# A change to a kernel

A Trainium2 kernel in Tile for eight cores. Each change is traced through the code before it is run; then its result is given, and at the end why.

## The inputs

From the reference program:

~~~python
kernel_name = 'mk_flamingo_gated_d1_seqx_r8_244991'
~~~

The reference program's inputs, by name, type and shape, before any split over the cores:

~~~text
x: bfloat16 [2, 512, 128]
ctx_768: bfloat16 [2, 154, 96]
g_xattn: bfloat16 [1]
g_ffn: bfloat16 [1]
L0_xattn_Wq: bfloat16 [128, 128]
L0_xattn_bq: bfloat16 [128]
L0_xattn_Wk: bfloat16 [96, 128]
L0_xattn_bk: bfloat16 [128]
L0_xattn_Wv: bfloat16 [96, 128]
L0_xattn_bv: bfloat16 [128]
L0_xattn_Wo: bfloat16 [128, 128]
L0_xattn_bo: bfloat16 [128]
L0_ffn_gate_w: bfloat16 [128, 8]
L0_ffn_w1: bfloat16 [8, 128, 512]
L0_ffn_b1: bfloat16 [8, 512]
L0_ffn_w2: bfloat16 [8, 512, 128]
L0_ffn_b2: bfloat16 [8, 128]
~~~

## The kernel

This version passes the check below.

~~~python
from concourse import mybir
BF = mybir.dt.bfloat16
F16 = mybir.dt.float16
F32 = mybir.dt.float32
AF = mybir.ActivationFunctionType
OP = mybir.AluOpType
AX = mybir.AxisListType
ET = mybir.EngineType
def input_shard_spec():
    return {
        "x": ("core_a", ("core_b", "hbm"), None),
        "ctx_768": ("core_a", None, None),
    }
def kernel(tc, ins, outs):
    nc = tc.nc
    out = outs[0]
    pe, dve, act, pool, sp = nc.tensor, nc.vector, nc.scalar, nc.gpsimd, nc.sync
    with tc.sbuf_pool(name="sb", bufs=1) as sb, tc.psum_pool(name="ps", bufs=1) as ps:
        def S(shape, dt, name):
            return sb.tile(shape, dt, name=name)
        def P(shape, dt, name, bank):
            return ps.tile(shape, dt, name=name, offset=bank * 2048)
        ident = S([128, 128], BF, "ident")
        onesb = S([128, 128], BF, "onesb")
        cmat = S([128, 128], BF, "cmat")
        x_s = S([128, 128], BF, "x_s")
        c_s = S([77, 192], BF, "c_s")
        wk = S([97, 128], BF, "wk")
        wv = S([97, 128], BF, "wv")
        wq = S([128, 128], BF, "wq")
        wo = S([128, 128], BF, "wo")
        bq = S([128, 128], BF, "bq")
        tie = S([128, 8], BF, "tie")
        bo = S([128, 1], BF, "bo")
        gw = S([128, 8], BF, "gw")
        g2 = S([128, 2], BF, "g2")
        w1 = S([128, 8, 512], BF, "w1")
        w2 = S([128, 8, 4, 128], BF, "w2")
        b1z = S([128, 512], BF, "b1z")
        b2z = S([128, 128], BF, "b2z")
        eps = S([128, 1], F32, "eps")
        cT = S([97, 256], BF, "cT")
        Vm = S([128, 4, 160], F16, "Vm")
        Vr = S([128, 4, 32], F16, "Vr")
        OM = S([128, 160], F16, "OM")
        OR = S([128, 32], F16, "OR")
        ohP = S([128, 4, 32], F16, "ohP")
        mask = S([128, 4], F32, "mask")
        mr = S([128, 4], F32, "mr")
        mrd = S([128, 32], F32, "mrd")
        mh = S([128, 16], F32, "mh")
        w1_d = ins["L0_ffn_w1"].rearrange("e d h -> d e h")
        w2_d = ins["L0_ffn_w2"].rearrange("e (p c) d -> p e (c d)", c=4)
        Km = [S([128, 128], F16, f"Km{j}") for j in range(4)]
        Pm = [S([128, 4, 128], BF, f"Pm{j}") for j in range(5)]
        sc = float(8 ** -0.5)
        M = S([128, 264], F16, "M")
        KR = S([128, 16, 32], F16, "KR")
        with tc.manual_schedule(engines={ET.PE, ET.Activation, ET.DVE, ET.Pool, ET.SP}):
            act.preload_act_table_set("natural_log_exp_and_others")
            dve.memset(onesb[:], 1.0)
            dve.memset(bq[:], 0.0)
            sp.dma_start(out=x_s[:], in_=ins["x"][0, :, :])
            sp.dma_start(out=wq[:], in_=ins["L0_xattn_Wq"][:, :])
            sp.dma_start(out=c_s[:], in_=ins["ctx_768"][0, :, :].rearrange("(p t) d -> p (t d)", t=2))
            sp.dma_start(out=wk[0:96, :], in_=ins["L0_xattn_Wk"][:, :])
            sp.dma_start(out=wk[96:97, :], in_=ins["L0_xattn_bk"][:].unsqueeze(0))
            sp.dma_start(out=g2[:, 0:1], in_=ins["g_xattn"][:].unsqueeze(0).to_broadcast([128, 1]))
            sp.dma_start(out=g2[:, 1:2], in_=ins["g_ffn"][:].unsqueeze(0).to_broadcast([128, 1]))
            sp.dma_start(out=wv[0:96, :], in_=ins["L0_xattn_Wv"][:, :])
            sp.dma_start(out=wo[:], in_=ins["L0_xattn_Wo"][:, :])
            pool.affine_select(ident[:], onesb[:], pattern=[[-1, 128]], compare_op=OP.is_equal, fill=0.0, base=0, channel_multiplier=1)
            pool.dma_start(out=bq[0:1, :], in_=ins["L0_xattn_bq"][:].unsqueeze(0))
            pool.dma_start(out=wv[96:97, :], in_=ins["L0_xattn_bv"][:].unsqueeze(0))
            pool.memset(b1z[:], -1e30)
            pool.dma_start(out=gw[:], in_=ins["L0_ffn_gate_w"][:, :])
            pool.dma_start(out=bo[:], in_=ins["L0_xattn_bo"][:].unsqueeze(1))
            for g in range(4):
                (sp, pool)[g % 2].dma_start(out=b1z[34 * g : 34 * g + 2, :], in_=ins["L0_ffn_b1"][2 * g : 2 * g + 2, :])
            pool.memset(OR[:], 0.0)
            for g in range(4):
                pool.memset(OR[32 * g : 32 * g + 26, 8 * g : 8 * g + 8], 1.0)
            for e in range(8):
                pool.memset(tie[:, e : e + 1], -e * 2.0**-31)
            pool.memset(b2z[:], 0.0)
            pool.dma_start(out=b2z[0:8, :], in_=ins["L0_ffn_b2"][:, :])
            pool.memset(ohP[:], 0.0)
            for i in range(2):
                e = slice(4 * i, 4 * i + 4)
                sp.dma_start(out=w1[:, e, :], in_=w1_d[:, e, :])
                sp.dma_start(out=w2[:, e, :, :].rearrange("p e c d -> p e (c d)"), in_=w2_d[:, e, :])
            dve.memset(eps[:], 1e-5)
            dve.memset(cT[:], 0.0)
            dve.memset(cT[96:97, 0:128], 1.0)
            dve.memset(cT[96:97, 128:256].rearrange("p (g k) -> p g k", g=4)[:, :, 0:26], 1.0)
            dve.memset(Vm[:], 0.0)
            dve.memset(OM[:], 0.0)
            dve.memset(OM[:].rearrange("p (j f) -> p j f", f=40)[:, :, 0:8], 1.0)
            dve.tensor_reduce(mask[:], ident[:].rearrange("p (q j d) -> p j q d", q=4, j=4), AX.XY, OP.add)
            dve.tensor_reduce(mh[:], ident[:].rearrange("p (h d) -> p h d", h=16), AX.X, OP.add)
            dve.tensor_reduce(mr[:], ident[:].rearrange("p (r k) -> p r k", r=4), AX.X, OP.add)
            dve.tensor_copy(mrd[:].rearrange("p (r d) -> p r d", r=4), mr[:].unsqueeze(2).to_broadcast([128, 4, 8]))
            act.activation(cmat[:], ident[:], AF.Copy, bias=-1.0 / 128)
            act.activation(M[:, 0:128], ident[:], AF.Copy, bias=-1.0 / 128)
            act.activation(M[:, 136:264], ident[:], AF.Copy)
            def dummy(k, t):
                for _ in range(k):
                    pe.matmul(t, lhsT=onesb[:], rhs=onesb[:])
            def dummy_cols(k, t):
                for _ in range(k):
                    for q in range(4):
                        pe.matmul(t[32 * q : 32 * q + 32, :], lhsT=onesb[:, 0:32], rhs=onesb[:], skip_group_check=True)
            p_R = P([128, 4, 128], F32, "p_R", 4)
            p_d = p_R[:, 0, :]
            dummy(16, p_d)
            p_xT = P([128, 128], BF, "p_xT", 0)
            pe.transpose(p_xT[:], x_s[:], ident[:])
            st1 = S([128, 6], F32, "st1")
            ag1 = S([128, 2], F32, "ag1")
            dve.bn_stats(st1[:], x_s[:])
            dve.bn_aggr(ag1[:], st1[:])
            xT = S([128, 128], BF, "xT")
            act.activation(xT[:], p_xT[:], AF.Copy)
            p_cs = P([128, 128], F32, "p_cs", 3)
            dummy(2, p_d)
            pe.matmul(p_cs[:], lhsT=onesb[:], rhs=wq[:])
            ln1 = S([128, 1], F32, "ln1")
            rs1 = S([128, 1], F32, "rs1")
            act.activation(ln1[:], ag1[:, 1:2], AF.Ln, bias=eps[:])
            csm = S([128, 128], F32, "csm")
            dve.tensor_tensor(csm[:], p_cs[:], ag1[:, 0:1].to_broadcast([128, 128]), OP.mult)
            act.activation(rs1[:], ln1[:], AF.Exp, scale=-0.5)
            p_XW = P([128, 128], F32, "p_XW", 2)
            dummy(1, p_d)
            pe.matmul(p_XW[:], lhsT=xT[:], rhs=wq[:])
            p_cT = P([96, 160], BF, "p_cT", 1)
            pe.transpose(p_cT[:, 0:77], c_s[:, 0:96], ident[0:77, 0:77])
            pe.transpose(p_cT[:, 80:157], c_s[:, 96:192], ident[0:77, 0:77])
            XW = S([128, 128], F16, "XW")
            dve.tensor_tensor(XW[:], p_XW[:], csm[:], OP.subtract)
            dg1 = S([128, 128], F16, "dg1")
            dve.tensor_scalar(dg1[:], ident[:], rs1[:], None, OP.mult)
            ga = S([128, 2], F32, "ga")
            gsn = S([128, 2], F32, "gsn")
            gt = S([128, 2], F32, "gt")
            ge = S([128, 2], F32, "ge")
            gd = S([128, 2], F32, "gd")
            gr = S([128, 2], F32, "gr")
            gn = S([128, 2], F32, "gn")
            cTv = p_cT[:].rearrange("p (t k) -> p t k", t=2)
            act.activation(cT[0:96, 0:128].rearrange("p (t k) -> p t k", t=2), cTv[:, :, 0:64], AF.Copy)
            act.activation(
                cT[0:96, 128:256].rearrange("p (g k) -> p g k", g=4)[:, :, 0:26].rearrange("p g (t k) -> p g t k", t=2),
                cTv[:, :, 64:77].unsqueeze(1).to_broadcast([96, 4, 2, 13]),
                AF.Copy,
            )
            p_Q = P([128, 128], F32, "p_Q", 5)
            p_K = P([128, 160], F32, "p_K", 7)
            p_V = P([128, 256], F32, "p_V", 6)
            dummy(5, p_d)
            pe.matmul(p_K[:, 0:128], lhsT=wk[:], rhs=cT[:, 0:128], skip_group_check=True)
            pe.matmul(p_K[:, 128:160], lhsT=wk[:], rhs=cT[:, 128:160], skip_group_check=True)
            pe.matmul(p_Q[:], lhsT=bq[:], rhs=onesb[:], start=True, stop=False)
            pe.matmul(p_Q[:], lhsT=XW[:], rhs=dg1[:], start=False, stop=True)
            QT = S([128, 128], F16, "QT")
            act.activation(QT[:], p_Q[:], AF.Copy)
            def keys(j):
                dve.scalar_tensor_tensor(Km[j][:], p_K[:, 0:128], 1.0, mask[:, j : j + 1].to_broadcast([128, 128]), OP.mult, OP.mult)
            keys(0)
            keys(1)
            dve.scalar_tensor_tensor(ga[:], g2[:], -1.0, g2[:], OP.mult, OP.max)
            dve.tensor_scalar(gsn[:], g2[:], 0.0, 2.0, OP.is_ge, OP.mult)
            act.activation(ge[:], ga[:], AF.Exp, scale=-2.0)
            p_S = P([128, 4, 512], F32, "p_S", 0)
            def scores(j0):
                for j in (j0, j0 + 1):
                    for q in range(4):
                        s = slice(32 * q, 32 * q + 32)
                        pe.matmul(p_S[:, q, 128 * j : 128 * j + 128], lhsT=Km[j][s, 0:128], rhs=QT[s, :])
            p_Z = P([128, 128], F32, "p_Z", 6)
            def exp(j):
                if j < 4:
                    act.activation(Pm[j][:], p_S[:, :, 128 * j : 128 * j + 128], AF.Exp, scale=sc)
                else:
                    act.activation(Pm[4][:], p_R[:], AF.Exp, scale=sc)
            def values(j):
                if j < 4:
                    kw = dict(start=j == 0, stop=j == 3, skip_group_check=True)
                    for q in range(4):
                        s = slice(32 * q, 32 * q + 32)
                        pe.matmul(p_Z[s, :], lhsT=OM[:, 32 * j : 32 * j + 32], rhs=Pm[j][:, q, :], **kw)
                    for q in range(4):
                        s = slice(32 * q, 32 * q + 32)
                        pe.matmul(p_O[s, :], lhsT=Vm[:, q, 32 * j : 32 * j + 32], rhs=Pm[j][:, q, :], **kw)
                else:
                    kw = dict(start=False, stop=False, skip_group_check=True)
                    for c in range(4):
                        s = slice(32 * c, 32 * c + 32)
                        pe.matmul(p_Z[s, :], lhsT=OR[:], rhs=Pm[4][:, c, :], **kw)
                    for c in range(4):
                        s = slice(32 * c, 32 * c + 32)
                        pe.matmul(p_O[s, :], lhsT=Vr[:, c, :], rhs=Pm[4][:, c, :], **kw)
            woT = S([128, 128], BF, "woT")
            WoM = S([128, 264], F16, "WoM")
            bog = S([128, 128], F16, "bog")
            Mlo = S([128, 8], BF, "Mlo")
            WoMlo = S([128, 8], BF, "WoMlo")
            dummy(3, p_d)
            scores(0)
            pe.matmul(p_V[:, 0:128], lhsT=cT[:, 0:128], rhs=wv[:], skip_group_check=True)
            pe.matmul(p_V[:, 128:256], lhsT=cT[:, 128:256], rhs=wv[:], skip_group_check=True)
            dummy(5, p_Q[:])
            exp(0)
            dve.scalar_tensor_tensor(
                KR[:],
                p_K[:, 128:160].unsqueeze(1).to_broadcast([128, 16, 32]),
                1.0,
                mh[:].unsqueeze(2).to_broadcast([128, 16, 32]),
                OP.mult,
                OP.mult,
            )
            keys(2)
            keys(3)
            dve.tensor_copy(
                Vm[:].rearrange("p q (j f) -> p q j f", f=40)[:, :, :, 0:8],
                p_V[:, 0:128].rearrange("p (q j d) -> p q j d", q=4, j=4),
            )
            dve.scalar_tensor_tensor(
                Vr[:],
                p_V[:, 128:256].rearrange("p (c f) -> p c f", c=4),
                1.0,
                mrd[:].unsqueeze(1).to_broadcast([128, 4, 32]),
                OP.mult,
                OP.mult,
            )
            for c in range(4):
                pe.matmul(p_R[:, c, :], lhsT=KR[:, 4 * c : 4 * c + 4, :], rhs=QT[:])
            exp(1)
            p_oT = P([128, 136], F32, "p_oT", 7)
            pe.matmul(p_oT[:, 0:128], lhsT=wo[:], rhs=ident[:], skip_group_check=True)
            pe.matmul(p_oT[:, 128:136], lhsT=cmat[:], rhs=gw[:], skip_group_check=True)
            dummy(5, p_Q[:])
            scores(2)
            p_O = P([128, 128], F32, "p_O", 5)
            values(0)
            exp(4)
            exp(2)
            dve.tensor_copy(woT[:], p_oT[:, 0:128])
            dve.tensor_scalar(M[:, 128:136], p_oT[:, 128:136], 0.5, None, OP.mult)
            dve.tensor_scalar(gd[:], ge[:], 1.0, None, OP.add)
            dve.tensor_scalar(gn[:], ge[:], -1.0, 1.0, OP.mult, OP.add)
            dve.scalar_tensor_tensor(Mlo[:], p_oT[:, 128:136], 0.5, M[:, 128:136], OP.mult, OP.subtract)
            dve.reciprocal(gr[:], gd[:])
            dve.scalar_tensor_tensor(gn[:], gsn[:], -1.0, gn[:], OP.add, OP.mult)
            dve.tensor_tensor(gt[:], gn[:], gr[:], OP.mult)
            dve.scalar_tensor_tensor(bog[:], bo[:].to_broadcast([128, 128]), 1.0, gt[:, 0:1].to_broadcast([128, 128]), OP.mult, OP.mult)
            values(1)
            values(4)
            p_wm = P([128, 264], F32, "p_wm", 7)
            pe.matmul(p_wm[:], lhsT=woT[:], rhs=M[:], start=True, stop=False, skip_group_check=True)
            pe.matmul(p_wm[:, 128:136], lhsT=woT[:], rhs=Mlo[:], start=False, stop=True, skip_group_check=True)
            dve.tensor_scalar(WoM[:], p_wm[:], gt[:, 0:1], None, OP.mult)
            dve.scalar_tensor_tensor(WoMlo[:], p_wm[:, 128:136], gt[:, 0:1], WoM[:, 128:136], OP.mult, OP.subtract)
            exp(3)
            values(2)
            dummy_cols(4, p_R[:, 0, :])
            values(3)
            p_C = P([128, 128], F32, "p_C", 7)
            p_X = P([128, 136], F32, "p_X", 4)
            kw = dict(start=False, stop=False, skip_group_check=True)
            for t, c in ((p_C, slice(0, 128)), (p_X, slice(128, 264))):
                pe.matmul(t[:], lhsT=xT[:], rhs=M[:, c], start=True, stop=False, skip_group_check=True)
                pe.matmul(t[:], lhsT=bog[:], rhs=M[:, c], **kw)
            pe.matmul(p_X[:, 0:8], lhsT=xT[:], rhs=Mlo[:], **kw)
            pe.matmul(p_X[:, 0:8], lhsT=onesb[:], rhs=tie[:], **kw)
            pe.matmul(p_X[:, 0:8], lhsT=bog[:], rhs=Mlo[:], **kw)
            p_CT = P([128, 128], F32, "p_CT", 0)
            pe.matmul(p_CT[:], lhsT=M[:, 0:128], rhs=xT[:], start=True, stop=False)
            pe.matmul(p_CT[:], lhsT=M[:, 0:128], rhs=bog[:], start=False, stop=False)
            p_h = [P([128, 4, 128], F32, f"p_h{i}", i) for i in range(1, 4)]
            p_d = p_h[2][:, 0, :]
            lnZ = S([128, 128], F32, "lnZ")
            rZ = S([128, 128], F32, "rZ")
            oT = S([128, 128], F16, "oT")
            act.activation(lnZ[:], p_Z[:], AF.Ln)
            act.activation(rZ[:], lnZ[:], AF.Exp, scale=-1.0)
            dve.tensor_tensor(oT[:], p_O[:], rZ[:], OP.mult)
            dummy(4, p_d)
            pe.matmul(p_C[:], lhsT=oT[:], rhs=WoM[:, 0:128], start=False, stop=True, skip_group_check=True)
            pe.matmul(p_X[:], lhsT=oT[:], rhs=WoM[:, 128:264], **kw)
            pe.matmul(p_X[:, 0:8], lhsT=oT[:], rhs=WoMlo[:], start=False, stop=True, skip_group_check=True)
            pe.matmul(p_CT[:], lhsT=WoM[:, 0:128], rhs=oT[:], start=False, stop=True)
            dummy(9, p_d)
            sq = S([128, 128], F32, "sq")
            ssq = S([128, 1], F32, "ssq")
            ln2 = S([128, 1], F32, "ln2")
            rs2 = S([128, 1], F32, "rs2")
            rs2h = S([128, 1], F16, "rs2h")
            dmA = [S([128, 128], BF, f"dmA{t}") for t in range(2)]
            mx = S([128, 1], F32, "mx")
            mx2 = S([128, 2], F32, "mx2")
            mA = S([128, 2], F32, "mA")
            x1T = S([128, 128], F16, "x1T")
            ohT = S([128, 128], F16, "ohT")
            xnT = [S([128, 128], F16, f"xnT{t}") for t in range(2)]
            act.activation(sq[:], p_C[:], AF.Square, accum_out=ssq[:])
            dve.tensor_reduce(mx[:], p_X[:, 0:8], AX.X, OP.max)
            dve.tensor_reduce(mx2[:], p_X[:, 0:8].rearrange("p (i t) -> p t i", t=2), AX.X, OP.max)
            dve.tensor_tensor(mA[:], mx2[:], mx[:].to_broadcast([128, 2]), OP.is_equal)
            dve.tensor_tensor(
                ohP[:, :, 0:8],
                p_X[:, 0:8].unsqueeze(1).to_broadcast([128, 4, 8]),
                mx[:].unsqueeze(2).to_broadcast([128, 4, 8]),
                OP.is_equal,
            )
            for t in range(2):
                (dve, pool)[t].tensor_tensor(dmA[t][:], ident[:], mA[:, t : t + 1].to_broadcast([128, 128]), OP.mult)
            p_oh = P([128, 128], F32, "p_oh", 6)
            pe.matmul(p_oh[:], lhsT=ohP[:].rearrange("p g e -> p (g e)"), rhs=ident[:])
            dve.tensor_copy(ohT[:], p_oh[:])
            act.activation(ln2[:], ssq[:], AF.Ln, scale=1.0 / 128, bias=eps[:])
            act.activation(x1T[:], p_CT[:], AF.Copy)
            act.activation(rs2h[:], ln2[:], AF.Exp, scale=-0.5)
            p_h.insert(0, P([128, 4, 128], F32, "p_h0", 0))
            act.preload_act_table_set("gelu_and_others")
            p_n = [P([128, 128], F32, f"p_n{t}", (5, 7)[t]) for t in range(2)]
            for t in range(2):
                pe.matmul(p_n[t][:], lhsT=rs2h[:].to_broadcast([128, 128]), rhs=dmA[t][:])
            for t in range(2):
                dve.tensor_tensor(xnT[t][:], p_n[t][:], x1T[:], OP.mult)
            b1v = b1z[:].rearrange("p (m c) -> p m c", c=4)
            for c in range(4):
                for i in range(4):
                    s = slice(32 * i, 32 * i + 8)
                    pe.matmul(p_h[i][:, c, :], lhsT=b1v[s, :, c], rhs=ohT[s, :], start=c == 0, stop=False, skip_group_check=True)
            td = S([128, 8], F32, "td")
            tr = S([128, 8], F32, "tr")
            te = S([128, 8], F32, "te")
            ts = S([128, 1], F32, "ts")
            tw = S([128, 1], F32, "tw")
            sg = S([128, 1], F32, "sg")
            gAB = S([128, 2], F32, "gAB")
            x1r = S([128, 128], F32, "x1r")
            dve.tensor_copy(x1r[:], p_X[:, 8:136])
            hx = S([128, 1], F32, "hx")
            th = S([128, 8], F32, "th")
            dve.tensor_copy(rs2[:], rs2h[:])
            dve.scalar_tensor_tensor(hx[:], mx[:], -1.0, rs2[:], OP.mult, OP.mult)
            def router():
                act.activation(th[:], p_X[:, 0:8], AF.Tanh, scale=rs2[:], bias=hx[:])
                dve.tensor_scalar(td[:], th[:], -1.0, 1.0, OP.mult, OP.add)
                dve.reciprocal(tr[:], td[:])
                dve.scalar_tensor_tensor(te[:], th[:], 1.0, tr[:], OP.add, OP.mult)
                dve.tensor_reduce(ts[:], te[:], AX.X, OP.add)
                dve.reciprocal(tw[:], ts[:])
                dve.tensor_tensor(sg[:], tw[:], gt[:, 1:2], OP.mult)
                dve.tensor_scalar(gAB[:], mA[:], sg[:], None, OP.mult)
            p_B = P([128, 128], F32, "p_B", 7)
            base = S([128, 128], F32, "base")
            h = []
            for i in range(4):
                for t in range(2):
                    w1v = w1[:, 2 * i + t, :].rearrange("p (m c) -> p m c", c=4)
                    for c in range(4):
                        pe.matmul(p_h[i][:, c, :], lhsT=w1v[:, :, c], rhs=xnT[t][:], start=False, stop=t == 1 and c == 3, skip_group_check=True)
                hi = S([128, 4, 128], BF, f"h{i}")
                act.activation(hi[:], p_h[i][:], AF.Gelu)
                h.append(hi)
                if i == 0:
                    router()
            pe.matmul(p_B[:], lhsT=ohT[:], rhs=b2z[:])
            dve.scalar_tensor_tensor(base[:], p_B[:], sg[:], x1r[:], OP.mult, OP.add)
            p_Y = [P([128, 128], F32, f"p_Y{t}", (5, 6)[t]) for t in range(2)]
            for i, t in ((0, 0), (0, 1), (1, 0), (1, 1), (2, 0), (3, 0), (2, 1), (3, 1)):
                for c in range(4):
                    pe.matmul(p_Y[t][:], lhsT=h[i][:, c, :], rhs=w2[:, 2 * i + t, c, :], start=i == 0 and c == 0, stop=i == 3 and c == 3)
            accA = S([128, 128], F32, "accA")
            acc = S([128, 128], BF, "mine")
            dve.scalar_tensor_tensor(accA[:], p_Y[0][:], gAB[:, 0:1], base[:], OP.mult, OP.add)
            dve.scalar_tensor_tensor(acc[:], p_Y[1][:], gAB[:, 1:2], accA[:], OP.mult, OP.add)
        every = S([128, 1024], BF, "every")
        with tc.collective(replica_groups=[list(range(8))], shared_outs=[every[:]], sems=1) as cc:
            (recv,) = cc.sems
            cc.remote_dma_broadcast_einops(every[:], acc[:], remote_sem=recv, repeat="R (p f) d -> S (R p) (f d)", sizes={"f": 8})
            cc.wait_inc(recv, 16, acquire=[every[:]])
        nc.sync.dma_start(out=out[:, :, :].flatten().rearrange("(p f) -> p f", p=128), in_=every[:])
~~~

## The check

Each version is built for the chip and then run in the instruction-level simulator with its race detector on. The run must end, and the outputs must be finite and agree with the reference within bounds. A version can fail by a data race, a semaphore race, a deadlock, NaN or inf, wrong values, a read of memory that it has not written, or a refusal by the build. The simulator fills memory that was never written with NaN and refuses most reads of bytes that still belong to an earlier tile. Tile gives a tile its slot at its first write; tiles of one tag take their slots in the order in which the code first writes them, while other ready work may be reordered; a deadlock over slots is found when the kernel is built.

## Change 1, to the kernel above

~~~diff
--- before.py
+++ after.py
@@ -49,6 +49,12 @@
         mr = S([128, 4], F32, "mr")
         mrd = S([128, 32], F32, "mrd")
         mh = S([128, 16], F32, "mh")
+        mhb = S([128, 32], BF, "mhb")
+        sq2 = S([128, 2, 160], BF, "sq2")
+        kc = S([128, 160], F16, "kc")
+        n2 = S([32, 2], F32, "n2")
+        bad = S([128, 1], BF, "bad")
+        fl = S([1, 1], mybir.dt.int32, "fl")
         w1_d = ins["L0_ffn_w1"].rearrange("e d h -> d e h")
         w2_d = ins["L0_ffn_w2"].rearrange("e (p c) d -> p e (c d)", c=4)
         Km = [S([128, 128], F16, f"Km{j}") for j in range(4)]
@@ -83,6 +89,9 @@
             for e in range(8):
                 pool.memset(tie[:, e : e + 1], -e * 2.0**-31)
             pool.memset(b2z[:], 0.0)
+            pool.memset(mhb[:], 0.0)
+            pool.memset(sq2[:, 1, 128:160], 0.0)
+            pool.memset(bad[:], 0.0)
             pool.dma_start(out=b2z[0:8, :], in_=ins["L0_ffn_b2"][:, :])
             pool.memset(ohP[:], 0.0)
             for i in range(2):
@@ -97,9 +106,6 @@
             dve.memset(OM[:], 0.0)
             dve.memset(OM[:].rearrange("p (j f) -> p j f", f=40)[:, :, 0:8], 1.0)
             dve.tensor_reduce(mask[:], ident[:].rearrange("p (q j d) -> p j q d", q=4, j=4), AX.XY, OP.add)
-            dve.tensor_reduce(mh[:], ident[:].rearrange("p (h d) -> p h d", h=16), AX.X, OP.add)
-            dve.tensor_reduce(mr[:], ident[:].rearrange("p (r k) -> p r k", r=4), AX.X, OP.add)
-            dve.tensor_copy(mrd[:].rearrange("p (r d) -> p r d", r=4), mr[:].unsqueeze(2).to_broadcast([128, 4, 8]))
             act.activation(cmat[:], ident[:], AF.Copy, bias=-1.0 / 128)
             act.activation(M[:, 0:128], ident[:], AF.Copy, bias=-1.0 / 128)
             act.activation(M[:, 136:264], ident[:], AF.Copy)
@@ -119,6 +125,7 @@
             ag1 = S([128, 2], F32, "ag1")
             dve.bn_stats(st1[:], x_s[:])
             dve.bn_aggr(ag1[:], st1[:])
+            dve.tensor_reduce(mh[:], ident[:].rearrange("p (h d) -> p h d", h=16), AX.X, OP.add)
             xT = S([128, 128], BF, "xT")
             act.activation(xT[:], p_xT[:], AF.Copy)
             p_cs = P([128, 128], F32, "p_cs", 3)
@@ -129,6 +136,7 @@
             act.activation(ln1[:], ag1[:, 1:2], AF.Ln, bias=eps[:])
             csm = S([128, 128], F32, "csm")
             dve.tensor_tensor(csm[:], p_cs[:], ag1[:, 0:1].to_broadcast([128, 128]), OP.mult)
+            dve.tensor_reduce(mr[:], ident[:].rearrange("p (r k) -> p r k", r=4), AX.X, OP.add)
             act.activation(rs1[:], ln1[:], AF.Exp, scale=-0.5)
             p_XW = P([128, 128], F32, "p_XW", 2)
             dummy(1, p_d)
@@ -140,6 +148,8 @@
             dve.tensor_tensor(XW[:], p_XW[:], csm[:], OP.subtract)
             dg1 = S([128, 128], F16, "dg1")
             dve.tensor_scalar(dg1[:], ident[:], rs1[:], None, OP.mult)
+            dve.tensor_copy(mrd[:].rearrange("p (r d) -> p r d", r=4), mr[:].unsqueeze(2).to_broadcast([128, 4, 8]))
+            dve.tensor_copy(mhb[:, 0:16], mh[:])
             ga = S([128, 2], F32, "ga")
             gsn = S([128, 2], F32, "gsn")
             gt = S([128, 2], F32, "gt")
@@ -211,6 +221,11 @@
             pe.matmul(p_V[:, 128:256], lhsT=cT[:, 128:256], rhs=wv[:], skip_group_check=True)
             dummy(5, p_Q[:])
             exp(0)
+            dve.tensor_copy(kc[:], p_K[:])
+            for j in (2, 3):
+                pool.tensor_tensor(Km[j][:], kc[:, 0:128], mask[:, j : j + 1].to_broadcast([128, 128]), OP.mult)
+            pool.tensor_tensor(sq2[:, 0, :], kc[:], kc[:], OP.mult)
+            pool.tensor_tensor(sq2[:, 1, 0:128], QT[:], QT[:], OP.mult)
             dve.scalar_tensor_tensor(
                 KR[:],
                 p_K[:, 128:160].unsqueeze(1).to_broadcast([128, 16, 32]),
@@ -219,8 +234,6 @@
                 OP.mult,
                 OP.mult,
             )
-            keys(2)
-            keys(3)
             dve.tensor_copy(
                 Vm[:].rearrange("p q (j f) -> p q j f", f=40)[:, :, :, 0:8],
                 p_V[:, 0:128].rearrange("p (q j d) -> p q j d", q=4, j=4),
@@ -253,9 +266,13 @@
             dve.reciprocal(gr[:], gd[:])
             dve.scalar_tensor_tensor(gn[:], gsn[:], -1.0, gn[:], OP.add, OP.mult)
             dve.tensor_tensor(gt[:], gn[:], gr[:], OP.mult)
-            dve.scalar_tensor_tensor(bog[:], bo[:].to_broadcast([128, 128]), 1.0, gt[:, 0:1].to_broadcast([128, 128]), OP.mult, OP.mult)
             values(1)
+            pool.tensor_tensor(bog[:], bo[:].to_broadcast([128, 128]), gt[:, 0:1].to_broadcast([128, 128]), OP.mult)
             values(4)
+            p_n2 = P([32, 320], F32, "p_n2", 4)
+            pe.matmul(p_n2[:], lhsT=mhb[:], rhs=sq2[:].rearrange("p t k -> p (t k)"))
+            dve.tensor_reduce(n2[:], p_n2[:].rearrange("p (t k) -> p t k", t=2), AX.X, OP.max)
+            pool.tensor_scalar(bad[0:32, :], n2[:, 0:1], n2[:, 1:2], 0.001, OP.mult, OP.is_ge)
             p_wm = P([128, 264], F32, "p_wm", 7)
             pe.matmul(p_wm[:], lhsT=woT[:], rhs=M[:], start=True, stop=False, skip_group_check=True)
             pe.matmul(p_wm[:, 128:136], lhsT=woT[:], rhs=Mlo[:], start=False, stop=True, skip_group_check=True)
@@ -263,8 +280,10 @@
             dve.scalar_tensor_tensor(WoMlo[:], p_wm[:, 128:136], gt[:, 0:1], WoM[:, 128:136], OP.mult, OP.subtract)
             exp(3)
             values(2)
-            dummy_cols(4, p_R[:, 0, :])
             values(3)
+            p_f = P([128, 1], F32, "p_f", 1)
+            pe.matmul(p_f[:], lhsT=onesb[:], rhs=bad[:])
+            dve.tensor_copy(fl[:], p_f[0:1, :])
             p_C = P([128, 128], F32, "p_C", 7)
             p_X = P([128, 136], F32, "p_X", 4)
             kw = dict(start=False, stop=False, skip_group_check=True)
@@ -277,8 +296,7 @@
             p_CT = P([128, 128], F32, "p_CT", 0)
             pe.matmul(p_CT[:], lhsT=M[:, 0:128], rhs=xT[:], start=True, stop=False)
             pe.matmul(p_CT[:], lhsT=M[:, 0:128], rhs=bog[:], start=False, stop=False)
-            p_h = [P([128, 4, 128], F32, f"p_h{i}", i) for i in range(1, 4)]
-            p_d = p_h[2][:, 0, :]
+            p_d = P([128, 128], F32, "p_dd", 3)[:]
             lnZ = S([128, 128], F32, "lnZ")
             rZ = S([128, 128], F32, "rZ")
             oT = S([128, 128], F16, "oT")
@@ -286,6 +304,52 @@
             act.activation(rZ[:], lnZ[:], AF.Exp, scale=-1.0)
             dve.tensor_tensor(oT[:], p_O[:], rZ[:], OP.mult)
             dummy(4, p_d)
+            lim = 10000.0 / sc
+            def guarded():
+                ma = S([128, 4], F32, "ma")
+                mb = S([128, 4], F32, "mb")
+                sK = S([128, 512], F32, "sK")
+                rK = S([128, 128], F32, "rK")
+                mq = S([128, 4, 32], BF, "mq")
+                Of = S([128, 128], F32, "Of")
+                Zl = S([128, 128], F32, "Zl")
+                Zr = S([128, 128], F32, "Zr")
+                for q in range(4):
+                    s = slice(32 * q, 32 * q + 32)
+                    p_a = P([128, 512], F32, f"p_a{q}", 1)
+                    p_b = P([128, 512], F32, f"p_b{q}", 2)
+                    p_c = P([128, 384], F32, f"p_c{q}", 3)
+                    for j in range(4):
+                        c = slice(128 * j, 128 * j + 128)
+                        pe.matmul(p_a[:, c], lhsT=Km[j][s, :], rhs=QT[s, :], skip_group_check=True)
+                        pe.matmul(p_b[:, c], lhsT=QT[s, :], rhs=Km[j][s, :], skip_group_check=True)
+                    kr = KR[:, 4 * q : 4 * q + 4, :]
+                    pe.matmul(p_c[:, 0:128], lhsT=QT[:], rhs=kr, skip_group_check=True)
+                    pe.matmul(p_c[:, 128:256], lhsT=kr, rhs=QT[:], skip_group_check=True)
+                    dve.tensor_reduce(ma[:], p_b[:].rearrange("p (j k) -> p j k", j=4), AX.X, OP.max)
+                    dve.tensor_reduce(mb[:], p_c[:, 0:128].rearrange("p (j k) -> p j k", j=4)[:, :, 0:26], AX.X, OP.max)
+                    dve.tensor_scalar(sK[:], p_a[:], lim, -lim, OP.min, OP.max)
+                    dve.tensor_scalar(rK[:], p_c[:, 128:256], lim, -lim, OP.min, OP.max)
+                    dve.tensor_tensor(ma[:], ma[:], mb[:], OP.max)
+                    dve.tensor_scalar(mq[:], ma[:].unsqueeze(2).to_broadcast([128, 4, 32]), lim, -lim, OP.min, OP.max)
+                    for j in range(4):
+                        pe.matmul(p_b[:, 128 * j : 128 * j + 128], lhsT=mq[:, j, 0:1].to_broadcast([128, 128]), rhs=ident[:], skip_group_check=True)
+                    pe.matmul(p_c[:, 256:384], lhsT=mq[:].rearrange("p j k -> p (j k)"), rhs=ident[:], skip_group_check=True)
+                    for a, m in ((sK[:], p_b[:]), (rK[:], p_c[:, 256:384])):
+                        dve.tensor_tensor(a, a, m, OP.subtract)
+                        dve.tensor_scalar(a, a, 100.0, None, OP.min)
+                    for j in range(4):
+                        act.activation(Pm[j][:, q, :], sK[:, 128 * j : 128 * j + 128], AF.Exp, scale=sc)
+                    act.activation(Pm[4][:, q, :], rK[:], AF.Exp, scale=sc)
+                for j in (0, 4, 1, 2, 3):
+                    values(j)
+                act.activation(Zl[:], p_Z[:], AF.Ln)
+                act.activation(Zr[:], Zl[:], AF.Exp, scale=-1.0)
+                act.activation(Of[:], p_O[:], AF.Copy)
+                pool.tensor_tensor(oT[:], Of[:], Zr[:], OP.mult)
+            flag = nc.values_load(fl[0:1, 0:1], engines=[ET.PE, ET.Activation, ET.DVE, ET.Pool], skip_runtime_bounds_check_because="only compared with zero")
+            with tc.If(flag != 0, preferred_fallthrough_block=False):
+                guarded()
             pe.matmul(p_C[:], lhsT=oT[:], rhs=WoM[:, 0:128], start=False, stop=True, skip_group_check=True)
             pe.matmul(p_X[:], lhsT=oT[:], rhs=WoM[:, 128:264], **kw)
             pe.matmul(p_X[:, 0:8], lhsT=oT[:], rhs=WoMlo[:], start=False, stop=True, skip_group_check=True)
@@ -321,7 +385,7 @@
             act.activation(ln2[:], ssq[:], AF.Ln, scale=1.0 / 128, bias=eps[:])
             act.activation(x1T[:], p_CT[:], AF.Copy)
             act.activation(rs2h[:], ln2[:], AF.Exp, scale=-0.5)
-            p_h.insert(0, P([128, 4, 128], F32, "p_h0", 0))
+            p_h = [P([128, 4, 128], F32, f"p_h{i}", i) for i in range(4)]
             act.preload_act_table_set("gelu_and_others")
             p_n = [P([128, 128], F32, f"p_n{t}", (5, 7)[t]) for t in range(2)]
             for t in range(2):
~~~

### Trace

1. The hunks in order.
 - New SBUF tiles `mhb`, `sq2`, `kc`, `n2`, `bad`, `fl`.
 - Three new `pool.memset` calls on `mhb`, `sq2[:, 1, 128:160]` and `bad`.
 - The `mh`, `mr` and `mrd` computations move later on DVE.
 - `mhb[:, 0:16]` is filled from `mh`.
 - `kc` is copied from `p_K` (bank 7). Km2, Km3 and the squares go to Pool, and `keys(2)` and `keys(3)` go.
 - `bog` moves from DVE to Pool.
 - `p_n2` [32, 320] in bank 4 feeds `n2` and `bad`.
 - `dummy_cols(4, p_R[:, 0, :])` goes. `p_f` in bank 1 feeds `fl`.
 - `p_d` becomes a new tile `p_dd` in bank 3 in place of `p_h[2]`.
 - `guarded()` sits under `tc.If`, with `p_a{q}`, `p_b{q}`, `p_c{q}` in banks 1, 2, 3.
 - All four `p_h` tiles are made after the branch.

2. Space. The added SBUF per partition is about 64 + 640 + 320 + 8 + 2 + 4 bytes outside the branch. Inside it `sK` takes 2048, `rK`, `Of`, `Zl`, `Zr` 512 each, `mq` 256. That is some 5.5 KB beside `w1` and `w2` at 8 KiB each, far below the limit.

3. Are the moved masks written before use? `mh` is reduced after `bn_aggr`, `mr` after `csm`, `mrd` and `mhb` after `dg1`. The first reader of `mh` is `KR`, of `mrd` is `Vr`, both later on DVE; `mhb` is first read by the `p_n2` matmul. All 32 columns of `mhb` are covered by the memset. Order holds.

4. Pool's new operands. `pool.tensor_tensor(Km[j][:], kc[:, 0:128], mask...)` reads SBUF only; `kc` exists because GpSimd cannot reach PSUM. `sq2[:, 0, :]` covers 160 columns, `sq2[:, 1, 0:128]` plus the zeroed 32 covers the rest, so the moving operand of 320 is wholly written. `bog` reads `bo` and `gt`, both SBUF. `scores(2)` reads Km2 and Km3 after the Pool writes through Tile's dependencies. No illegal operand appears.

5. Does `p_n2` clash with `p_R` in bank 4? It occupies 320 × 4 = 1280 bytes. `p_R` is last read by `exp(4)`, before `values(4)`, and the one later writer of `p_R`, `dummy_cols`, is removed. `p_X` follows in bank 4 after `n2` is read. The lifetimes p_R, p_n2, p_X are disjoint.

6. Is the branch taken? `bad` is max|k|² · max|q|² ≥ 0.001 per head. Zero columns 16 to 31 give 0. The limit is low for layer-normalised queries, so the flag is probably nonzero. The branch must be valid at build in either case.

7. Branch values. For q = 0, `p_a[:, c]` is keys by queries and `p_b` is queries by keys, so `ma` is [query, j]. The matmul of broadcast `mq` with `ident` gives m of query n on every partition, matching `sK`. `p_c[:, 256:384]` gives mq[n, j] on row (j, k), matching `rK`. Six padding keys may exceed the maximum; the clamp at 100 gives exp(35.4), finite, and `OR` is zero on rows 26 to 31 while padded `Vr` is zero because the padded `cT` columns are zero. `lim` is 10000 / 0.3536 = 28284, finite in bf16. The same rounded maximum enters Z and O, so it cancels. For q = 1 and q = 3 only the row strip changes. Values look right.

8. Row tiles in one bank. `p_a0` uses row strip 0, `p_a1` strip 32, both in bank 1. The Trainium skill's PSUM page says different row tiles must not write one bank together. Between them `dve.tensor_scalar(sK[:], p_a[:], ...)` reads `p_a0`, and `p_a1` takes the bytes only after that read. Closed by that read. `p_b` has the DVE subtraction as its last reader likewise.

9. Open groups. `p_C` (7), `p_X` (4) and `p_CT` (0) stay open over the branch. The branch writes banks 1, 2, 3, 5 and 6 only. Per that page, `first_mm` clears only its own bank, so the open sums survive. `values(0)` restarts `p_Z` and `p_O` with `start=j == 0`, and both tiles are still in place until `p_oh` and `p_n`.

10. Bank 3 remains: who owns it around the branch? `p_d = P([128, 128], F32, "p_dd", 3)[:]` is first written by `dummy(4, p_d)`, just before the branch. Inside, `p_c = P([128, 384], F32, f"p_c{q}", 3)` is at the same offset 3 · 2048 = 6144; bytes 0 to 511 of the bank belong to both. After the branch the unchanged line `dummy(9, p_d)` writes `p_dd` again; nothing rebinds `p_d` between. So the lifetime of `p_dd` runs from before `p_c0` to after `p_c3`.

11. Following that. A tile's release depends on all its accessors, so `p_dd` is released only once `dummy(9, p_d)` has run. The first write of `p_c0` needs those bytes and so waits for the release. Both are PE work in a hand-fixed order, `p_c0` first and `dummy(9)` after the branch. `p_c0` waits on the release, the release on `dummy(9)`, and `dummy(9)` on PE passing `p_c0`. That is a cycle.

12. Could overlapping lifetimes at one offset be harmless? Before the change the fixed-offset tiles are kept disjoint: `dummy(5, p_Q[:])` ends before `p_O` takes bank 5, and `p_h0` is made only after `x1T` has read `p_CT`. The change itself drops `dummy_cols` on `p_R` once `p_n2` takes bank 4, and moves `p_h` past the branch. `p_dd` is the only tile straddling another at the same bytes. The builder's treatment of an explicit offset is not printed, which leaves room for ordering by address alone; then the dummy results, never read, would do no harm.

13. Flag path. `p_f` in bank 1 follows the last read of `p_S` by `exp(3)`; `fl` is a float-to-int copy of a count up to 16. `oT` is rewritten by Pool from `Of` and `Zr` in SBUF, and PE reads it after the branch. No fault found here.

14. Weighing. The arithmetic of the guarded path holds. The one structural fault is bank 3: `p_dd` is still owed `dummy(9, p_d)` when `p_c0` claims its bytes. It lies in the static order, so it would be met at build whatever the flag. The forecast is a deadlock over that PSUM space, with a pass remaining if fixed offsets are merely ordered by address.

Verdict before the run: it deadlocks (chance of passing: 30 in 100).

### Result

The version deadlocked.

~~~text
concourse.bass_interp.DeadlockException: Deadlock detected!
Tile p_c0_441 (needed by I-430, BassTileConditionalBlock from kernel.py::351) is waiting for a slot of tag 'offset=6144 bytes=2048 bufs=1 align_bytes=32' of pool 'ps' (bufs=1); all of that tag's slots are held by p_dd_413.
If the tiles on a line above must be live at the same time, raise bufs= for their tag or give some of them another tag.
If tiles on the same bytes must be live at the same time, give one of them other bytes, for example with offset= or a larger ring window.
Core 0, ins I-615, InstMatmult from kernel.py::353 deadlocked waiting for instruction I-614, InstTensorTensor from kernel.py::349 to complete in instruction I-615
Core 0, ins I-615, InstMatmult from kernel.py::353 deadlocked waiting for instruction I-430, BassTileConditionalBlock from kernel.py::351 to start in instruction I-615
Core 0, ins I-616, InstMatmult from kernel.py::354 deadlocked waiting for instruction I-614, InstTensorTensor from kernel.py::349 to complete in instruction I-616
Core 0, ins I-616, InstMatmult from kernel.py::354 deadlocked waiting for instruction I-615, InstMatmult from kernel.py::353 to start in instruction I-616
Core 0, ins I-617, InstMatmult from kernel.py::355 deadlocked waiting for instruction I-614, InstTensorTensor from kernel.py::349 to complete in instruction I-617
Core 0, ins I-617, InstMatmult from kernel.py::355 deadlocked waiting for instruction I-616, InstMatmult from kernel.py::354 to start in instruction I-617
Core 0, ins I-618, InstMatmult from kernel.py::356 deadlocked waiting for instruction I-614, InstTensorTensor from kernel.py::349 to complete in instruction I-618
Core 0, ins I-618, InstMatmult from kernel.py::356 deadlocked waiting for instruction I-617, InstMatmult from kernel.py::355 to start in instruction I-618
Core 0, ins I-619, InstMatmult from kernel.py::114 deadlocked waiting for instruction I-618, InstMatmult from kernel.py::356 to start in instruction I-619
[cut]
~~~

## Trying a fix

Steps 10 and 11 found it. `p_c0_441` cannot get offset 6144 for block I-430, line 351, while `p_dd_413` awaits `dummy(9, p_d)`; I-619, from line 114, is its first matmul, queued behind I-618. The listing is cut there. Splitting the tile ends its lifetime before the branch.

~~~diff
--- before.py
+++ after.py
@@ -355,4 +355,5 @@
             pe.matmul(p_X[:, 0:8], lhsT=oT[:], rhs=WoMlo[:], start=False, stop=True, skip_group_check=True)
             pe.matmul(p_CT[:], lhsT=WoM[:, 0:128], rhs=oT[:], start=False, stop=True)
+            p_d = P([128, 128], F32, "p_de", 3)[:]
             dummy(9, p_d)
             sq = S([128, 128], F32, "sq")
~~~

`p_dd` now ends with `dummy(4, p_d)`, so the branch can take bank 3; `p_de` starts after the branch and ends before `p_h3`. No bytes are added, as the new tile uses the same 2048-byte slot. Banks 1 and 2 have no tile used on both sides of the branch, while `p_O` and `p_Z` are meant to be shared. The remaining risk is a fault in the guarded block or the flag load that the deadlock hid. Chance of passing: 77 in 100.

The patched version passed the check.

The pass confirms that `p_de` after the branch removes the deadlock, and that no fault in the guarded block or the flag load makes this check fail. It does not show which way the flag fell, so the guarded values are not proven, and the patched version was not run on a chip. The patch cures the fault for the check and gives up no part of the change; the printed code shows no second place to mend.

## Why change 1 failed

The rule that decides the case is that a tile keeps its slot until its last access, writes whose results are never read included. Tile's release, which depends on all accessors, gives it, and the message and the repair bear it out. Before the change the same two dummies spanned one tile, `p_h[2]`, safely, because no other tile took bank 3 between them.

On a chip. The build stops while the instructions are being ordered, so no program exists and nothing reaches a chip.

The trace in hindsight. The forecast before the run was right, and by the true cause, with steps 10 and 11 deciding it.

Step 3 is false in "The first reader of `mh` is `KR`": `dve.tensor_copy(mhb[:, 0:16], mh[:])` reads it earlier, still after the reduce. Step 7 is false in "only the row strip changes": `kr = KR[:, 4 * q : 4 * q + 4, :]` and `Pm[j][:, q, :]` change with q too.

The doubt in step 12, that fixed offsets might be "ordered by address alone", is settled by the message: the offset forms a tag with one slot. Step 6's "probably nonzero" was a guess, and the cycle does not depend on it. The pass of the patched version does not say whether the values in step 7 were computed.

To carry over. When a change puts code, in a branch or not, between two uses of a tile placed at a fixed offset, check that no other tile first written there overlaps its bytes, counting writes whose results are never read as uses.
